# Operands of the expert up-projection matmuls: split float32r terms replaced by direct fp32 operands

A Trainium2 kernel in raw Bass, reviewed for correctness before it was run.

## The reference

~~~python
import numpy as np
import jax
import jax.numpy as jnp
def _softmax(x, axis=-1):
    return jax.nn.softmax(x, axis=axis)
def _gelu(x):
    return jax.nn.gelu(x, approximate=True)
def _silu(x):
    return jax.nn.silu(x)
def _sigmoid(x):
    return jax.nn.sigmoid(x)
def _layernorm(x, axis=-1, eps=1e-05):
    m = jnp.mean(x, axis=axis, keepdims=True)
    v = jnp.var(x, axis=axis, keepdims=True)
    return (x - m) / jnp.sqrt(v + eps)
def _scatter_add(tgt, idx, src, axis=0):
    return tgt.at[idx].add(src)
def _segment_sum(src, seg, n):
    return jax.ops.segment_sum(src, seg, n)
kernel_name = 'mk_adaln_attn_ffn_d1_seqx_r8_04c0f9'
def setup_inputs(seed: int=0):
    np.random.seed(seed)
    _w = jnp.asarray
    def _rec_inputs():
        import jax
        import jax.numpy as jnp
        _rk = jax.random.key(seed)
        x = -0.0003929 + 0.9999 * jax.random.normal(jax.random.fold_in(_rk, 1), (8, 128, 128), jnp.float32)
        _lenS = 128 - jax.random.randint(jax.random.fold_in(_rk, 7), (8,), 0, max(1, 128 // 4) + 1, jnp.int32)
        _lenS2 = 128 - jax.random.randint(jax.random.fold_in(_rk, 8), (8,), 0, max(1, 128 // 4) + 1, jnp.int32)
        itok_B_0_63 = jax.random.randint(jax.random.fold_in(_rk, 11), (8,), 0, 64, jnp.int32)
        condB_zX = jax.random.uniform(jax.random.fold_in(_rk, 12), (8,), jnp.float32, 0.0, 0.983423)
        condB_zY = jax.random.uniform(jax.random.fold_in(_rk, 13), (8,), jnp.float32, 0.0, 0.979075)
        condB_zR = jax.random.uniform(jax.random.fold_in(_rk, 14), (8,), jnp.float32, 0.0, 0.9968)
        return (x, itok_B_0_63, condB_zX, condB_zY, condB_zR)
    x, itok_B_0_63, condB_zX, condB_zY, condB_zR = _rec_inputs()
    def _L0_cond_setup():
        import jax, jax.numpy as jnp
        import numpy as np
        NUM_CATEGORIES = 64
        INPUT_DIM = 128
        HIDDEN_DIM = 128
        B = 32
        S = 64
        key = jax.random.key(seed)
        kx, kc, kw = jax.random.split(key, 3)
        x = jax.random.normal(kx, (B, S, INPUT_DIM), dtype=jnp.float32)
        cat_ids = jax.random.randint(kc, (B,), 0, NUM_CATEGORIES, dtype=jnp.int32)
        W = 0.02 * jax.random.normal(kw, (NUM_CATEGORIES, INPUT_DIM, HIDDEN_DIM), dtype=jnp.float32)
        b = jnp.zeros((NUM_CATEGORIES, HIDDEN_DIM), dtype=jnp.float32)
        return {'x': x, 'cat_ids': cat_ids, 'W': W, 'b': b}
    _L0_cond_all = _L0_cond_setup()
    _L0_cond_in = {k: v for k, v in _L0_cond_all.items() if k in ('W', 'b')}
    del _L0_cond_all
    def _L0_attn_setup():
        import jax, jax.numpy as jnp
        import numpy as np
        import math
        D_MODEL = 128
        N_HEADS = 16
        D_HEAD = D_MODEL // N_HEADS
        LSR_RANK = 32
        B, T = (4, 256)
        key = jax.random.key(seed)
        ks = jax.random.split(key, 11)
        s = 1.0 / math.sqrt(D_MODEL)
        x = jax.random.normal(ks[0], (B, T, D_MODEL), dtype=jnp.float32)
        Wq = jax.random.uniform(ks[1], (D_MODEL, D_MODEL), minval=-s, maxval=s)
        bq = jax.random.uniform(ks[2], (D_MODEL,), minval=-s, maxval=s)
        Wk = jax.random.uniform(ks[3], (D_MODEL, D_MODEL), minval=-s, maxval=s)
        bk = jax.random.uniform(ks[4], (D_MODEL,), minval=-s, maxval=s)
        Wv = jax.random.uniform(ks[5], (D_MODEL, D_MODEL), minval=-s, maxval=s)
        bv = jax.random.uniform(ks[6], (D_MODEL,), minval=-s, maxval=s)
        Wo = jax.random.uniform(ks[7], (D_MODEL, D_MODEL), minval=-s, maxval=s)
        bo = jax.random.uniform(ks[8], (D_MODEL,), minval=-s, maxval=s)
        Wq_lsr = jax.random.normal(ks[9], (N_HEADS, D_HEAD, LSR_RANK)) / math.sqrt(D_HEAD)
        Wk_lsr = jax.random.normal(ks[10], (N_HEADS, D_HEAD, LSR_RANK)) / math.sqrt(D_HEAD)
        return {'x': x, 'Wq': Wq, 'bq': bq, 'Wk': Wk, 'bk': bk, 'Wv': Wv, 'bv': bv, 'Wo': Wo, 'bo': bo, 'Wq_lsr': Wq_lsr, 'Wk_lsr': Wk_lsr}
    _L0_attn_all = _L0_attn_setup()
    _L0_attn_in = {k: v for k, v in _L0_attn_all.items() if k in ('Wq', 'bq', 'Wk', 'bk', 'Wv', 'bv', 'Wo', 'bo', 'Wq_lsr', 'Wk_lsr')}
    del _L0_attn_all
    def _L0_cond2_setup():
        import jax, jax.numpy as jnp
        import numpy as np
        key = jax.random.key(seed)
        k1, k2, k3, k4 = jax.random.split(key, 4)
        B, H, W = (64, 128, 128)
        return {'y': jax.random.uniform(k1, (B, H, W), dtype=jnp.float32), 'zX': jax.random.uniform(k2, (B, 1), dtype=jnp.float32), 'zY': jax.random.uniform(k3, (B, 1), dtype=jnp.float32), 'zR': jax.random.uniform(k4, (B, 1), dtype=jnp.float32), 'dx': 1, 'dy': 1}
    _L0_cond2_all = _L0_cond2_setup()
    _L0_cond2_in = {k: v for k, v in _L0_cond2_all.items() if k in ()}
    del _L0_cond2_all
    def _L0_ffn_setup():
        import jax, jax.numpy as jnp
        import numpy as np
        E = 8
        TOP_K = 2
        D = 128
        H = 2 * D
        key = jax.random.key(seed)
        k0, k1, k2, k3, k4 = jax.random.split(key, 5)
        scale = 0.02
        x = jax.random.normal(k0, (4, 256, D), dtype=jnp.float32)
        Wg = jax.random.normal(k1, (D, E), dtype=jnp.float32) * scale
        W1 = jax.random.normal(k2, (E, D, H), dtype=jnp.float32) * scale
        W2 = jax.random.normal(k3, (E, D, H), dtype=jnp.float32) * scale
        W3 = jax.random.normal(k4, (E, H, D), dtype=jnp.float32) * scale
        return {'x': x, 'Wg': Wg, 'W1': W1, 'W2': W2, 'W3': W3}
    _L0_ffn_all = _L0_ffn_setup()
    _L0_ffn_in = {k: v for k, v in _L0_ffn_all.items() if k in ('Wg', 'W1', 'W2', 'W3')}
    del _L0_ffn_all
    return {'x': x, 'itok_B_0_63': itok_B_0_63, 'condB_zX': condB_zX, 'condB_zY': condB_zY, 'condB_zR': condB_zR, 'L0_cond_W': _L0_cond_in['W'], 'L0_cond_b': _L0_cond_in['b'], 'L0_attn_Wq': _L0_attn_in['Wq'], 'L0_attn_bq': _L0_attn_in['bq'], 'L0_attn_Wk': _L0_attn_in['Wk'], 'L0_attn_bk': _L0_attn_in['bk'], 'L0_attn_Wv': _L0_attn_in['Wv'], 'L0_attn_bv': _L0_attn_in['bv'], 'L0_attn_Wo': _L0_attn_in['Wo'], 'L0_attn_bo': _L0_attn_in['bo'], 'L0_attn_Wq_lsr': _L0_attn_in['Wq_lsr'], 'L0_attn_Wk_lsr': _L0_attn_in['Wk_lsr'], 'L0_ffn_Wg': _L0_ffn_in['Wg'], 'L0_ffn_W1': _L0_ffn_in['W1'], 'L0_ffn_W2': _L0_ffn_in['W2'], 'L0_ffn_W3': _L0_ffn_in['W3']}
def reference(x, itok_B_0_63, condB_zX, condB_zY, condB_zR, L0_cond_W, L0_cond_b, L0_attn_Wq, L0_attn_bq, L0_attn_Wk, L0_attn_bk, L0_attn_Wv, L0_attn_bv, L0_attn_Wo, L0_attn_bo, L0_attn_Wq_lsr, L0_attn_Wk_lsr, L0_ffn_Wg, L0_ffn_W1, L0_ffn_W2, L0_ffn_W3):
    import jax
    import jax.numpy as jnp
    def _L0_cond_ref(x, cat_ids, W, b):
        import jax, jax.numpy as jnp
        import numpy as np
        NUM_CATEGORIES = 64
        INPUT_DIM = 128
        HIDDEN_DIM = 128
        B = 32
        S = 64
        selected_W = W[cat_ids]
        selected_b = b[cat_ids]
        out = jnp.einsum('bsd,bdh->bsh', x, selected_W) + selected_b[:, None, :]
        return out
    def _L0_attn_ref(x, Wq, bq, Wk, bk, Wv, bv, Wo, bo, Wq_lsr, Wk_lsr):
        import jax, jax.numpy as jnp
        import numpy as np
        import math
        D_MODEL = 128
        N_HEADS = 16
        D_HEAD = D_MODEL // N_HEADS
        LSR_RANK = 32
        B, T = (4, 256)
        Bq, Tq, _ = x.shape
        def split_heads(y):
            return y.reshape(Bq, Tq, N_HEADS, D_HEAD).transpose(0, 2, 1, 3)
        q = split_heads(x @ Wq.T + bq)
        k = split_heads(x @ Wk.T + bk)
        v = split_heads(x @ Wv.T + bv)
        q_lr = jnp.einsum('bhtd,hdr->bhtr', q, Wq_lsr)
        k_lr = jnp.einsum('bhtd,hdr->bhtr', k, Wk_lsr)
        scale = 1.0 / math.sqrt(max(LSR_RANK, 1))
        scores = jnp.einsum('bhir,bhjr->bhij', q_lr, k_lr) * scale
        causal_mask = jnp.triu(jnp.ones((Tq, Tq), dtype=bool), k=1)
        scores = jnp.where(causal_mask, jnp.float32(-jnp.inf), scores)
        attn = jax.nn.softmax(scores, axis=-1)
        y = jnp.einsum('bhij,bhjd->bhid', attn, v)
        y = y.transpose(0, 2, 1, 3).reshape(Bq, Tq, D_MODEL)
        return y @ Wo.T + bo
    def _L0_cond2_ref(y, zX, zY, zR, dx, dy):
        import jax, jax.numpy as jnp
        import numpy as np
        yp_x = jnp.pad(y, ((0, 0), (0, 0), (1, 1)), mode='reflect')
        lap_x = (yp_x[:, :, :-2] - 2.0 * y + yp_x[:, :, 2:]) / (dx * dx)
        yp_y = jnp.pad(y, ((0, 0), (1, 1), (0, 0)), mode='reflect')
        lap_y = (yp_y[:, :-2, :] - 2.0 * y + yp_y[:, 2:, :]) / (dy * dy)
        du_dt = zX[:, :, None] * lap_x + zY[:, :, None] * lap_y + zR[:, :, None] * y * (1.0 - y)
        return du_dt
    def _L0_ffn_ref(x, Wg, W1, W2, W3):
        import jax, jax.numpy as jnp
        import numpy as np
        E = 8
        TOP_K = 2
        D = 128
        H = 2 * D
        logits = jnp.einsum('bsd,de->bse', x, Wg)
        top_vals, top_idx = jax.lax.top_k(logits, TOP_K)
        probs = jax.nn.softmax(top_vals, axis=-1)
        onehot = jax.nn.one_hot(top_idx, E, dtype=x.dtype)
        weights = jnp.einsum('bsk,bske->bse', probs, onehot)
        out = jnp.zeros_like(x)
        for e in range(E):
            u = jnp.einsum('bsd,dh->bsh', x, W1[e])
            v = jnp.einsum('bsd,dh->bsh', x, W2[e])
            h = u * jax.nn.sigmoid(u) * v
            y = jnp.einsum('bsh,hd->bsd', h, W3[e])
            out = out + y * weights[..., e][..., None]
        return out
    x = x + _L0_attn_ref(_L0_cond_ref(x, itok_B_0_63, L0_cond_W, L0_cond_b), L0_attn_Wq, L0_attn_bq, L0_attn_Wk, L0_attn_bk, L0_attn_Wv, L0_attn_bv, L0_attn_Wo, L0_attn_bo, L0_attn_Wq_lsr, L0_attn_Wk_lsr)
    x = x + _L0_ffn_ref(_L0_cond2_ref(x, condB_zX[:, None], condB_zY[:, None], condB_zR[:, None], 1, 1), L0_ffn_Wg, L0_ffn_W1, L0_ffn_W2, L0_ffn_W3)
    return x
_drawn_inputs = setup_inputs
def setup_inputs(seed=0):
    import zlib
    import numpy as np
    out = dict(_drawn_inputs(seed))
    spreads = {'L0_cond_b': (0.0, 0.1)}
    factors = {'condB_zX': 2.922,
     'condB_zY': 4.148,
     'L0_cond_W': 3.619,
     'L0_attn_Wq': 8.0,
     'L0_attn_bq': 8.0,
     'L0_attn_Wk': 8.0,
     'L0_attn_bk': 8.0,
     'L0_attn_Wq_lsr': 8.0,
     'L0_attn_Wk_lsr': 8.0}
    for name, (base, spread) in spreads.items():
        noise = np.random.default_rng([zlib.crc32(name.encode()), seed]).standard_normal(out[name].shape)
        drawn = base * np.exp(spread * noise) if base else spread * noise
        out[name] = jnp.asarray(drawn.astype(out[name].dtype))
    for name, factor in factors.items():
        out[name] = (out[name] * factor).astype(out[name].dtype)
    return out
~~~

## The kernel before

This version passed the check below.

Parts that the change does not touch are left out, as marked.

~~~python
import concourse.bass as bass
from concourse import mybir
from contextlib import ExitStack
def adaln_attention_reaction_moe(
    nc: bass.Bass,
    x: bass.AP,
    category: bass.AP,
    coef_x: bass.AP,
    coef_y: bass.AP,
    coef_r: bass.AP,
    cond_w: bass.AP,
    cond_b: bass.AP,
    wq: bass.AP,
    bq: bass.AP,
    wk: bass.AP,
    bk: bass.AP,
    wv: bass.AP,
    bv: bass.AP,
    wo: bass.AP,
    bo: bass.AP,
    wq_lsr: bass.AP,
    wk_lsr: bass.AP,
# ... lines 23 to 27 left out
):
# ... lines 29 to 33 left out
    ALU = mybir.AluOpType
    ACT = mybir.ActivationFunctionType
    AX = mybir.AxisListType.X
    B, T, D = x.shape
    CATS = cond_w.shape[0]
    H, DH, RANK = wq_lsr.shape
    E, _, HID = w1.shape
    PAIRS = B // 2
    HALF = B // 2
    QR = 4
    QC = H // QR
    SLOTS = 2 * E
    GROUPS = 2 * QR
    SCALE = float(RANK) ** -0.5
    MASKED = -1e30
    assert D == T == H * DH == 128 and HID == 256 and B == 8 and QC == 4
    ctx = ExitStack()
    with ctx:
        def sb(name, shape, dt=F32):
            return ctx.enter_context(nc.sbuf_tensor(name, shape, dt))
        def pb(name):
            return ctx.enter_context(nc.psum_tensor(name, [128, 512], F32))
        def sem(name):
            return ctx.enter_context(nc.semaphore(name))
# ... lines 58 to 68 left out
        w_gate_sb = sb("w_gate_sb", [D, E])
        w12_nat = sb("w12_nat", [D, 2, E, HID])
        w3_sb = sb("w3_sb", [128, E, 2, D])
        ident = sb("ident", [128, 128])
# ... lines 73 to 113 left out
        du = sb("du", [T, 2, D])
        duT = sb("duT", [D, 2, T])
        duT_hi = sb("duT_hi", [D, 2 * T], F32R)
        duT_lo = sb("duT_lo", [D, 2 * T], F32R)
        logits = sb("logits", [T, 2, E])
        top8 = sb("top8", [T, 2, 8])
# ... lines 120 to 228 left out
        def _(sp):
# ... lines 230 to 237 left out
            for i, w in enumerate((w1, w2)):
                sp.dma_start(w12_nat[:, i, :, :], w.rearrange("e d h -> d e h")).then_inc(in_w12[i], 16)
            sp.dma_start(w3_sb[:, :, :, :], w3.rearrange("e (c h) d -> h e c d", c=2)).then_inc(in_w3, 16)
            with sp.Fori(0, PAIRS) as f:
# ... lines 242 to 246 left out
        def _(pool):
# ... lines 248 to 290 left out
            for q in range(QC):
                pool.wait_ge(hi_done, q + 1)
                pool.tensor_tensor(w12_lo[:, 1, 2 * q:2 * q + 2, :], w12_nat[:, 1, 2 * q:2 * q + 2, :],
                                   w12_hi[:, 1, 2 * q:2 * q + 2, :].bitcast(F32), ALU.subtract).then_inc(lo_done, 1)
            sides(0)
# ... lines 296 to 301 left out
        def _(act):
# ... lines 303 to 317 left out
            def exps(p, g):
                G = GROUPS * p + g
# ... lines 320 to 327 left out
            def copy_probsT(p, g):
                G = GROUPS * p + g
# ... lines 330 to 345 left out
            def copy_duT(p):
                act.wait_ge(duT_mm, p + 1)
                nc.scalar.activation(duT[:, :, :], ps_m[:, 0:2 * T].rearrange("d (b s) -> d b s", b=2), ACT.Copy)\
                    .then_inc(duT_cp, 1)
            def tanh_slot(f, s):
# ... lines 351 to 370 left out
            def round_w12(q):
                if q == 0:
                    act.wait_ge(in_w12[0], 16)
                    act.wait_ge(in_w12[1], 16)
                nc.scalar.activation(w12_hi[:, :, 2 * q:2 * q + 2, :], w12_nat[:, :, 2 * q:2 * q + 2, :], ACT.Copy)\
                    .then_inc(hi_done, 1)
            act.wait_ge(lsr_tr, 1)
# ... lines 378 to 415 left out
        def _(dve):
            def row_max(p, g):
                dve.wait_ge(s_done, GROUPS * p + g + 1)
                nc.vector.tensor_reduce(neg_max[:, g % 2, :], ps_s[g % 2][:, :].rearrange("i (c j) -> i c j", c=QC),
                                        AX, ALU.max, negate=True).then_inc(max_done, 1)
            def stage_pair(p, gone):
                if gone is not None:
# ... lines 423 to 473 left out
            def split_duT(p):
                if not isinstance(p, int):
                    dve.wait_ge(uv_done, SLOTS * p)
                dve.wait_ge(duT_cp, p + 1)
                flat = duT[:, :, :].rearrange("d b t -> d (b t)")
                nc.vector.tensor_copy(duT_hi[:, :], flat).then_inc(duh_cp, 1)
                dve.wait_ge(duh_cp, p + 1)
                nc.vector.tensor_tensor(duT_lo[:, :], flat, duT_hi[:, :].bitcast(F32), ALU.subtract)\
                    .then_inc(dul_cp, 1)
            def rank_experts(f):
# ... lines 484 to 518 left out
            def add_expert(f, e):
# ... lines 520 to 526 left out
                for b in range(2):
                    base = x1[:, b, 1:D + 1] if e == 0 else acc[:, b, :]
                    into = result[:, b, :] if e == E - 1 else acc[:, b, :]
                    last = nc.vector.scalar_tensor_tensor(into, ps_y[e % 2][:, D * b:D * b + D],
                                                          gates[:, b, e:e + 1], base, ALU.mult, ALU.add)
                last.then_inc(acc_done, 1)
# ... lines 533 to 543 left out
            def w1_rest(q):
                dve.wait_ge(hi_done, q + 1)
                nc.vector.tensor_tensor(w12_lo[:, 0, 2 * q:2 * q + 2, :], w12_nat[:, 0, 2 * q:2 * q + 2, :],
                                        w12_hi[:, 0, 2 * q:2 * q + 2, :].bitcast(F32), ALU.subtract)\
                    .then_inc(lo_done, 1)
# ... lines 549 to 552 left out
            dve.wait_ge(in_cond_b, 32)
            dve.wait_ge(c_iota, 2)
            nc.vector.tensor_copy(cat_f[:, :], cat_i[:, :]).then_inc(cast_done, 1)
            nc.vector.tensor_copy(part_f[:, :], part_i[:, :]).then_inc(cast_done, 1)
            nc.vector.tensor_copy(expert_f[:, :], expert_i[:, :]).then_inc(cast_done, 1)
            dve.wait_ge(cast_done, 3)
            nc.vector.tensor_scalar(onehot[:, :], cat_f[:, :], part_f[:, 0:1], None, ALU.is_equal)\
                .then_inc(onehot_done, 1)
            dve.wait_ge(proj_tr, 1)
            nc.vector.tensor_copy(proj_wT[:, :, :], ps_s[0][:, 0:384].rearrange("d (i h) -> d i h", i=3))\
                .then_inc(proj_cp, 1)
            dve.wait_ge(fold_mm, 1)
            dve.wait_ge(c_heads, 3)
            nc.vector.scalar_tensor_tensor(
                fold[:, :].rearrange("k (h d) -> k h d", h=H), ps_t[:, 0:128].rearrange("k (h d) -> k h d", h=H), SCALE,
                head_rows[:, :].rearrange("k (h a) -> k h a", a=1).to_broadcast([128, H, DH]), ALU.mult, ALU.mult)\
                .then_inc(fold_cp, 1)
            dve.wait_ge(cb_mm, 1)
            nc.vector.tensor_copy(cond_bias[:, :], ps_y[0][:, 0:B]).then_inc(cb_cp, 1)
            dve.wait_ge(cb_cp, 1)
            bias_h(0)
            dve.wait_ge(wk_mm, 1)
            nc.vector.tensor_copy(wkT[:, :], ps_y[1][:, 0:128]).then_inc(wk_cp, 1)
            nc.vector.tensor_copy(bk_fold[:, :], ps_y[1][:, 128:129]).then_inc(wk_cp, 1)
            dve.wait_ge(wk_cp, 2)
            bias_k(0)
            dve.wait_ge(k_cp, 1)
            dve.wait_ge(q_cp, 1)
            dve.wait_ge(v_cp, 1)
            dve.wait_ge(c_zero, 1)
            stage_pair(0, None)
            dve.wait_ge(in_coef, 48)
            def rows(i):
                return coef_rows[:, i, :].rearrange("t (p b) -> t p b", b=2)
            nc.vector.tensor_copy(coef[:, :, 0, :], rows(0)).then_inc(coef_done, 1)
            nc.vector.tensor_copy(coef[:, :, 1, :], rows(1)).then_inc(coef_done, 1)
            nc.vector.tensor_scalar(coef[:, :, 2, :], rows(2), -1.0, None, ALU.mult).then_inc(coef_done, 1)
            nc.vector.scalar_tensor_tensor(coef[:, :, 3, :], rows(0), -2.0, rows(2), ALU.mult, ALU.add)\
                .then_inc(coef_done, 1)
            fill = {1: [lambda: bias_h(1)], 3: [lambda: bias_k(1), lambda: copy_yraw(0, 0)],
                    4: [lambda: w1_rest(0)], 5: [lambda: w1_rest(1), lambda: copy_yraw(0, 0)],
                    6: [lambda: w1_rest(2)], 7: [lambda: w1_rest(3)]}
            fill[3] = fill[3][:1]
            for g in range(GROUPS):
                row_max(0, g)
                for step in fill.get(g, []):
                    step()
            copy_yraw(0, 1)
            invert_sums(0)
            norm_y(0)
            dve.wait_ge(k_cp, 2)
            dve.wait_ge(q_cp, 2)
            dve.wait_ge(v_cp, 2)
            stage_pair(1, 1)
            dve.wait_ge(xbo_done, 2)
            dve.wait_ge(coef_done, 4)
            first_residual(0)
            diffuse(0)
            split_duT(0)
            with dve.Fori(0, PAIRS - 1) as f:
                for s in range(SLOTS):
                    silu(f, s)
                    if s < GROUPS:
                        row_max(f + 1, s)
                    gate_hidden(f, s)
                    if s == 0:
                        rank_experts(f)
                    if s == 1:
                        weigh_experts(f)
                    if s >= 2 and s % 2 == 0:
                        add_expert(f, s // 2 - 1)
                    if s == 5:
                        copy_yraw(f + 1, 0)
                    if s == 9:
                        copy_yraw(f + 1, 1)
                        invert_sums(f + 1)
                    if s == 10:
                        norm_y(f + 1)
                        stage_pair((f + 2) % PAIRS, f + 2)
                    if s == 12:
                        first_residual(f + 1)
                    if s == 13:
                        diffuse(f + 1)
                    if s == 15:
                        split_duT(f + 1)
                add_expert(f, E - 1)
            for s in range(SLOTS):
                silu(PAIRS - 1, s)
                gate_hidden(PAIRS - 1, s)
                if s == 0:
                    rank_experts(PAIRS - 1)
                if s == 1:
                    weigh_experts(PAIRS - 1)
                if s >= 2 and s % 2 == 0:
                    add_expert(PAIRS - 1, s // 2 - 1)
            add_expert(PAIRS - 1, E - 1)
        @block.tensor
        def _(pe):
            mm = nc.tensor.matmul
            def transpose_x(half):
                pe.wait_ge(in_x[half], 16)
                if half:
                    pe.wait_ge(v_cp, half)
                for b in range(HALF):
                    last = nc.tensor.transpose(ps_uv[0][:, T * b:T * b + T], x_nat[:, HALF * half + b, :], ident[:, :])
                last.then_inc(xT_mm, 1)
            def condition(half):
                pe.wait_ge(xT_cp, half + 1)
                if half:
                    pe.wait_ge(hT_cp, half)
                for b in range(HALF):
                    pe.wait_ge(in_cond_w[HALF * half + b], 16)
                    last = mm(ps_uv[1][:, T * b:T * b + T], cond_w_sb[:, HALF * half + b, :],
                              xT[:, HALF * half + b, :], start=True, stop=True)
                last.then_inc(hT_mm, 1)
            def project_q(half):
                pe.wait_ge(hT_cp, half + 1)
                if half:
                    pe.wait_ge(q_cp, half)
                mm(ps_y[0][:, :], proj_wT[:, 0, :], hT[:, HALF * half:HALF * half + HALF, :],
                   start=True, stop=True).then_inc(q_mm, 1)
            def project_k(half):
                if half:
                    pe.wait_ge(k_cp, half)
                mm(ps_y[1][:, :], wkT[:, :], hT[:, HALF * half:HALF * half + HALF, :],
                   start=True, stop=True).then_inc(k_mm, 1)
            def project_v(half):
                pe.wait_ge(xT_cp, half + 1)
                for b in range(HALF):
                    last = mm(ps_uv[0][:, D * b:D * b + D], hT[:, HALF * half + b, :], proj_wT[:, 1, :],
                              start=True, stop=True)
                last.then_inc(v_mm, 1)
            def scores(p, g):
                G = GROUPS * p + g
                b, r = g // QR, g % QR
                pe.wait_ge(k_masked, QR * p + r + 1)
                if g >= 2 or not isinstance(p, int):
                    pe.wait_ge(exp_done, G - 1)
                mm(ps_s[g % 2][:, :], ident_b[:, :], causal_b[:, :, :], start=True, stop=False)
                mm(ps_s[g % 2][:, :], qk[:, 0, b, :], k_head[:, b, r, :, :], start=False, stop=True)\
                    .then_inc(s_done, 1)
            def transpose_probs(p, g):
                G = GROUPS * p + g
                pe.wait_ge(exp_done, G + 1)
                if g >= 1 or not isinstance(p, int):
                    pe.wait_ge(pT_cp, G)
                for c in range(QC):
                    last = nc.tensor.transpose(ps_t[:, T * c:T * c + T], probs[:, g % 2, c, :], ident[:, :])
                last.then_inc(pT_done, 1)
            def weigh_values(p, g):
                b, r = g // QR, g % QR
                pe.wait_ge(pT_cp, GROUPS * p + g + 1)
                if g == 0:
                    pe.wait_ge(v_staged, p + 1)
                    if not isinstance(p, int):
                        pe.wait_ge(top_done, p)
                if g == QR:
                    pe.wait_ge(yraw_cp, 2 * p + 1)
                for c in range(QC):
                    last = mm(ps_m[32 * c:32 * c + 32, T * b:T * b + T], v_pad[:, QC * b + c, 32 * r:32 * r + 32],
                              probsT[:, g % 2, c, :], start=r == 0, stop=r == QR - 1)
                last.then_inc(av_done, 1)
            def transpose_y(p):
                pe.wait_ge(yraw_cp, 2 * p + 2)
                for b in range(2):
                    last = nc.tensor.transpose(ps_m[:, D * b:D * b + D], yT_raw[:, b, :], ident[:, :])
                last.then_inc(ytr_done, 1)
            def transpose_y_back(p):
                pe.wait_ge(ynorm_done, p + 1)
                for b in range(2):
                    last = nc.tensor.transpose(ps_m[:, T * b:T * b + T], y_nat[:, b, :], ident[:, :])
                last.then_inc(yT_mm, 1)
            def project_out(p):
                pe.wait_ge(yT_cp, p + 1)
                for b in range(2):
                    last = mm(ps_m[:, D * b:D * b + D], yT[:, b, :], proj_wT[:, 2, :], start=True, stop=True)
                last.then_inc(o_done, 1)
            def laplace_tokens(p):
                pe.wait_ge(x1_done, p + 1)
                mm(ps_m[:, 0:2 * D], stencil[:, :], x1[:, :, 1:D + 1], start=True, stop=True).then_inc(lap_done, 1)
            def transpose_du(p):
                pe.wait_ge(du_done, p + 1)
                for b in range(2):
                    last = nc.tensor.transpose(ps_m[:, T * b:T * b + T], du[:, b, :], ident[:, :])
                last.then_inc(duT_mm, 1)
            def score_experts(p):
                pe.wait_ge(duT_cp, p + 1)
                for b in range(2):
                    last = mm(ps_m[:, E * b:E * b + E], duT[:, b, :], w_gate_sb[:, :], start=True, stop=True)
                last.then_inc(lg_mm, 1)
            def expert_up(f, s):
                e, c = s // 2, s % 2
                if s == 0:
                    pe.wait_ge(dul_cp, f + 1)
                if s >= 2:
                    pe.wait_ge(hid_done, SLOTS * f + s - 1)
                for i in range(2):
                    w_hi = w12_hi[:, i, e, 128 * c:128 * c + 128]
                    w_lo = w12_lo[:, i, e, 128 * c:128 * c + 128]
                    into = ps_uv[s % 2][:, 2 * T * i:2 * T * i + 2 * T]
                    mm(into, w_hi, duT_hi[:, :], start=True, stop=False)
                    mm(into, w_hi, duT_lo[:, :], start=False, stop=False)
                    last = mm(into, w_lo, duT_hi[:, :], start=False, stop=True)
                last.then_inc(uv_done, 1)
            def expert_down(f, s):
                e, c = s // 2, s % 2
                pe.wait_ge(hid_done, SLOTS * f + s + 1)
                if c == 0 and e >= 2:
                    pe.wait_ge(acc_done, E * f + e - 1)
                for b in range(2):
                    last = mm(ps_y[e % 2][:, D * b:D * b + D], hidden[:, s % 2, b, :], w3_sb[:, e, c, :],
                              start=c == 0 and b == 0, stop=c == 1, skip_group_check=True)
                last.then_inc(y_done, 1)
            pe.wait_ge(c_id, 2)
            pe.wait_ge(in_proj, 48)
            for i in range(3):
                last = nc.tensor.transpose(ps_s[0][:, 128 * i:128 * i + 128], proj_w[:, i, :], ident[:, :])
            last.then_inc(proj_tr, 1)
            pe.wait_ge(in_lsr, 32)
            for i in range(2):
                last = nc.tensor.transpose(ps_s[1][0:RANK, 128 * i:128 * i + 128], lsr_nat[:, i, :], ident[:, :])
            last.then_inc(lsr_tr, 1)
            transpose_x(0)
            pe.wait_ge(lsr_cp, 1)
            mm(ps_t[:, 0:128], lsrT[:, 1, :], lsrT[:, 0, :], start=True, stop=True).then_inc(fold_mm, 1)
            pe.wait_ge(onehot_done, 1)
            mm(ps_y[0][:, 0:B], cond_b_sb[:, :], onehot[:, :], start=True, stop=True).then_inc(cb_mm, 1)
            condition(0)
            pe.wait_ge(fold_cp, 1)
            pe.wait_ge(in_wk, 16)
            pe.wait_ge(in_cols, 48)
            mm(ps_y[1][:, 0:128], wk_nat[:, :], fold[:, :], start=True, stop=True)
            mm(ps_y[1][:, 128:129], fold[:, :], cols_in[:, 1:2], start=True, stop=True).then_inc(wk_mm, 1)
            pe.wait_ge(proj_cp, 1)
            pe.wait_ge(cb_cp, 1)
            project_q(0)
            pe.wait_ge(wk_cp, 2)
            project_k(0)
            project_v(0)
            pe.wait_ge(c_id, 3)
            pe.wait_ge(c_causal, 2)
            fill = {0: transpose_x, 1: condition, 2: project_q, 3: lambda half: (project_k(half), project_v(half))}
            for g in range(GROUPS + 2):
                if g < GROUPS:
                    scores(0, g)
                if 1 <= g <= GROUPS:
                    transpose_probs(0, g - 1)
                if g >= 2:
                    weigh_values(0, g - 2)
                if g in fill:
                    fill[g](1)
            transpose_y(0)
            transpose_y_back(0)
            project_out(0)
            pe.wait_ge(c_stencil, 6)
            laplace_tokens(0)
            transpose_du(0)
            pe.wait_ge(in_gate, 16)
            score_experts(0)
            pe.wait_ge(lo_done, 2 * QC)
            pe.wait_ge(in_w3, 16)
            with pe.Fori(0, PAIRS - 1) as f:
                for s in range(SLOTS):
                    expert_up(f, s)
                    if s < GROUPS:
                        scores(f + 1, s)
                    if s == SLOTS - 1:
                        score_experts(f + 1)
                    if s >= 1:
                        expert_down(f, s - 1)
                    if 1 <= s <= GROUPS:
                        transpose_probs(f + 1, s - 1)
                    if 2 <= s <= GROUPS + 1:
                        weigh_values(f + 1, s - 2)
                    if s == 10:
                        transpose_y(f + 1)
                    if s == 11:
                        transpose_y_back(f + 1)
                    if s == 12:
                        project_out(f + 1)
                    if s == 13:
                        laplace_tokens(f + 1)
                    if s == 14:
                        transpose_du(f + 1)
                expert_down(f, SLOTS - 1)
            for s in range(SLOTS):
                expert_up(PAIRS - 1, s)
                if s >= 1:
                    expert_down(PAIRS - 1, s - 1)
            expert_down(PAIRS - 1, SLOTS - 1)
_INS = ["x", "itok_B_0_63", "condB_zX", "condB_zY", "condB_zR", "L0_cond_W", "L0_cond_b", "L0_attn_Wq", "L0_attn_bq",
        "L0_attn_Wk", "L0_attn_bk", "L0_attn_Wv", "L0_attn_bv", "L0_attn_Wo", "L0_attn_bo", "L0_attn_Wq_lsr",
        "L0_attn_Wk_lsr", "L0_ffn_Wg", "L0_ffn_W1", "L0_ffn_W2", "L0_ffn_W3"]
_OUT = ((8, 128, 128), "float32")
def kernel(**inputs):
    import numpy as _np
    import concourse.bacc as _bacc
    from concourse import mybir as _mybir
    from concourse.bass_utils import run_bass_kernel_spmd as _run
    nc = _bacc.Bacc("TRN2", target_bir_lowering=False, num_devices=1)
    arrays, args = {}, []
    for name in _INS:
        a = _np.ascontiguousarray(inputs[name])
        arrays[f"in_{name}_dram"] = a
        args.append(nc.dram_tensor(f"in_{name}_dram", a.shape, _mybir.dt.from_np(a.dtype), kind="ExternalInput").ap())
    shape, dtype = _OUT
    args.append(nc.dram_tensor("out_dram", shape, _mybir.dt.from_np(_np.dtype(dtype)), kind="ExternalOutput").ap())
    adaln_attention_reaction_moe(nc, *args)
    r = _run(nc, [arrays], core_ids=[0])
    return r.results[0]["out_dram"]
~~~

## The change

The up-projection of each expert slot is computed directly from the original fp32 weights in `w12_nat` and the transposed reaction term in `duT`. One fp32 matmul per projection replaces the sum of three float32r products built from high and low parts. The result still lands in the same half of `ps_uv[s % 2]`, and `uv_done` still rises once per slot. The aim is a simpler inner product with full fp32 operands.

~~~diff
--- before.py
+++ after.py
@@ -749,11 +749,9 @@
                 for i in range(2):
                     w_hi = w12_hi[:, i, e, 128 * c:128 * c + 128]
                     w_lo = w12_lo[:, i, e, 128 * c:128 * c + 128]
                     into = ps_uv[s % 2][:, 2 * T * i:2 * T * i + 2 * T]
-                    mm(into, w_hi, duT_hi[:, :], start=True, stop=False)
-                    mm(into, w_hi, duT_lo[:, :], start=False, stop=False)
-                    last = mm(into, w_lo, duT_hi[:, :], start=False, stop=True)
+                    last = mm(into, w12_nat[:, i, e, 128 * c:128 * c + 128], duT[:, :, :], start=True, stop=True)
                 last.then_inc(uv_done, 1)
             def expert_down(f, s):
                 e, c = s // 2, s % 2
                 pe.wait_ge(hid_done, SLOTS * f + s + 1)
~~~

## The check

The check is the build for the chip, then a run in the instruction-level simulator with its race detector on. The run must end, and the outputs must be finite and agree with the reference within bounds. The ways it can end:

A. it passes
B. a data race: two accesses to the same memory (SBUF, PSUM or DRAM) that nothing orders, a PSUM bank conflict among them
C. a semaphore race: a wait that different increments can meet, or an increment or clear that is not ordered with a wait and can change what the wait sees
D. deadlock or hang: instructions wait on each other for ever, whether the build finds the cycle, the simulator stops, or the run times out
E. NaN or inf turns up in an output or on the way
F. wrong values: finite, but they differ from the reference by more than the check allows
G. a read of memory that was never written or still holds another tile's data, or an access out of bounds
H. the build refuses the kernel: no space, an operand or instruction that the hardware rules do not allow, or a check of the builder such as low-precision accumulation
I. the chip stops the program with an error

## The review, before the run

**What moved.** `expert_up` used to read `w12_hi`, `w12_lo`, `duT_hi` and `duT_lo`. It now reads `w12_nat` and `duT`. All semaphores are unchanged, so the question is whether the old ordering protects the new operands.

**`duT`, the riskiest buffer.** ScalarE writes it in `copy_duT(p)`, whose only visible wait is `act.wait_ge(duT_mm, p + 1)`. It used to have two readers. One is `score_experts` on TensorE. The other is `split_duT` on VectorE, which copies it into `duT_hi` and `duT_lo`.

The copies were guarded against reuse by `dve.wait_ge(uv_done, SLOTS * p)`. For p = f+1 this waits for all sixteen up-projections of pair f. `copy_duT` shows no such wait, because `expert_up` did not read `duT` before.

The TensorE order near the end of a trip is:
- s = 14: `expert_up(f, 14)`, `expert_down(f, 13)`, `transpose_du(f + 1)`, which raises `duT_mm` to f+2.
- s = 15: `expert_up(f, 15)`, then `score_experts(f + 1)`, which waits for `duT_cp >= f + 2`.

Matmuls complete in program order (the Trainium skill, "TensorE: Matmul & The Clock Gate"). So `duT_mm = f + 2` proves that slots 0 to 14 have finished reading `duT`. It proves nothing about slot 15, which is issued after the transpose.

The wait on `duT_cp` comes after `expert_up(f, 15)`, so it does not order that read either. At s = 15, `expert_up` waits only for `hid_done >= 16f + 14`, which has nothing to do with the copy.

The one thing that could save it is ScalarE's own order. If `copy_duT(f + 1)` follows `tanh_slot(f, 15)`, a wait there on `uv_done = 16f + 16` would cover slot 15. Those lines are left out, but the visible schedule argues against it.
- The TensorE steps just before are consumed in the same slot: laplace and diffuse at 13, `project_out` and `first_residual` at 12.
- The next TensorE step follows one slot later. A transpose at 14 and `score_experts` at 15 put the copy at 14.
- `score_experts` stands ahead of `expert_down(f, 14)`, which also suggests that `duT` is expected early.

With the copy in slot 14, ScalarE overwrites `duT` while `expert_up(f, 15)` may be streaming it. This can happen in trips f = 0, 1 and 2. Slot 15 is expert 7, second half, so its values could also mix pair f with pair f+1. The detector should report the unordered pair first.

**First fill of `duT`.** `score_experts(0)` waits for `duT_cp >= 1`, and `expert_up(0, 0)` waits for `dul_cp >= 1`, which follows `duT_cp`. Safe. The final pair has no later copy. Safe.

**`w12_nat`.** It is filled by DMA. ScalarE waits for both `in_w12` semaphores, then raises `hi_done`. GpSimd and VectorE wait on that and raise `lo_done` four times each. TensorE waits for `2 * QC` = 8 before the loop, so the load is ordered transitively. No later writer is visible.

**`ps_uv`.** The two groups occupy columns 0–255 and 256–511 of one bank. The second `start=True` clears written-bits across the bank, not data (the Trainium skill, "PSUM — Partial Sum Buffer"). The first group is already complete. Reuse is still guarded by `hid_done >= 16f + s - 1`. Safe.

**Counts.** `uv_done` rises once per slot, 16 per pair, as before. `duh_cp`, `dul_cp`, `hi_done` and `lo_done` keep their producers. The high and low tensors are written and no longer read by TensorE, which is harmless. No new wait exists, so no new deadlock does either.

**Shapes and types.** The weight slice is [128, 128]. `duT[:, :, :]` is [128, 2, 128] into [128, 256]; `project_q` likewise passes a 3-D moving operand to a 2-D output. `score_experts` already uses `duT` as an operand. The build should accept it.

**Numerics.** Unsplit fp32 operands should be at least as close as the three-term split. The gating path is untouched.

**Least trusted place:** the write in `copy_duT(f + 1)` against the read in `expert_up(f, 15)`.

A 19%, B 70%, C 1%, D 1%, E 1%, F 5%, G 1%, H 2%, I 0%.

Forecast: B

## The result

The version failed with a data race.

~~~text
RaceCondition: Single-core race (core 0)
WRITE(duT) without proper synchronization with prior op READ(duT) which is PE instruction #277, but this WRITE is only synchronized with PE instructions through #275.
Prior Instruction I-1685 :  PE Matmult out=[dt.float32@ps_uv1_set+256:[[512, 128], [1, 256]]] in=[dt.float32@duT_set:[[256, 128], [1, 256]], dt.float32@w12_nat_set+3968:[[4096, 128], [1, 128]]] start_tensor_calc=True stop_tensor_calc=True tile_size=(128, 128) tile_position=(0, 0)  update:S[uv_done]++1
Current Instruction I-601 : ACT Activation wait:S[duT_mm]>=R[Activation_tmp_580] out=[dt.float32@duT_set:[[256, 128], [1, 256]]] in=[dt.float32@ps_m_set:[[512, 128], [1, 256]], 0, 1, 0] func=ActivationFunctionType.Copy  update:S[duT_cp]++1
~~~

## The repair

A later version passed the same check. Against the failing version:

~~~diff
--- before.py
+++ after.py
@@ -339,18 +339,20 @@
             def reaction(p):
                 act.wait_ge(x1_done, p + 1)
                 act.wait_ge(coef_staged, p + 1)
                 for b in range(2):
                     last = nc.scalar.activation(react[:, b, :], x1[:, b, 1:D + 1], ACT.Identity,
                                                 scale=coef_p[:, 2, b:b + 1], bias=coef_p[:, 3, b:b + 1])
                 last.then_inc(react_done, 1)
             def copy_duT(p):
                 act.wait_ge(duT_mm, p + 1)
+                if not isinstance(p, int):
+                    act.wait_ge(uv_done, SLOTS * p)
                 nc.scalar.activation(duT[:, :, :], ps_m[:, 0:2 * T].rearrange("d (b s) -> d b s", b=2), ACT.Copy)\
                     .then_inc(duT_cp, 1)
             def tanh_slot(f, s):
                 act.wait_ge(uv_done, SLOTS * f + s + 1)
                 nc.scalar.activation(tanh_u[:, s % 2, :], ps_uv[s % 2][:, 0:2 * T], ACT.Tanh, scale=0.5)\
                     .then_inc(tanh_done, 1)
             def tanh_gap(f):
                 act.wait_ge(gap_done, f + 1)
                 nc.scalar.activation(gap_t[:, :], gap[:, :], ACT.Tanh, scale=0.5).then_inc(gap_tanh, 1)
~~~

## Why

**The fault.** The change gave `duT` a new reader without giving its writer a new wait. In the failing version `expert_up` reads `duT[:, :, :]` directly:

`last = mm(into, w12_nat[:, i, e, 128 * c:128 * c + 128], duT[:, :, :], start=True, stop=True)`

The writer is `copy_duT`. Before its ScalarE write it has one wait, `act.wait_ge(duT_mm, p + 1)`. Before the change TensorE read `duT` only in `score_experts`. The up-projections read `duT_hi` and `duT_lo`, and the rewrite of those was held by `dve.wait_ge(uv_done, SLOTS * p)` in `split_duT`. When the reads moved to `duT`, that guard stayed on the old buffers.

**Which read the tool names.** The read operand is `w12_nat_set+3968`. Per partition, `w12_nat` has index 2048·i + 256·e + 128·c. 3968 = 2048 + 7·256 + 128, so i = 1, e = 7, c = 1, which is slot 15. The output `ps_uv1_set+256` agrees: `s % 2` is 1, and 2·T·1 is 256.

**Which trip.** Counting one PE instruction per matmul or transpose, and none for waits, gives:
- prologue up to `project_v(0)`: 23
- attention of pair 0: 80, plus 14 from `fill`
- `transpose_y(0)` through `score_experts(0)`: 11, total 128
- trip f = 0 through `expert_up(0, 15)`: 32 up-projections, 28 down-projections, 80 for attention, 9 for `transpose_y` through `transpose_du`, total 149

128 + 149 = 277, the number in the message. The two matmuls of slot 15 are therefore #276 and #277, and #275 is the last transpose of `transpose_du(1)`, which raises `duT_mm` to 2.

**The order of events.** In trip 0, TensorE issues `transpose_du(1)` in slot 14 and then `expert_up(0, 15)`. ScalarE's `copy_duT(1)` waits for `duT_mm >= 2`, which proves PE progress to #275 only. Nothing makes it wait for #276 and #277. Later, `score_experts(1)` waits for `duT_cp`, but that orders the copy before the scoring, not slot 15 before the copy.

The line "only synchronized with PE instructions through #275" also shows that ScalarE had not waited for slot 15's `uv_done` before this write. So the copy does not follow `tanh_slot(0, 15)`.

**The repair.** The two added lines in `copy_duT` are the whole of it:

`if not isinstance(p, int):`
`act.wait_ge(uv_done, SLOTS * p)`

For p = f + 1 the wait is 16(f + 1). `uv_done` rises once per slot, on the second matmul of the slot, and matmuls complete in order. Reaching that count therefore means that every read of `duT` by the up-projections of trips 0 to f has finished. For the copy outside the loop, p is the integer 0 and no earlier up-projection exists.

This cures the hazard: it adds the missing ordering of write after read. It adds no cycle in the version that passed. On TensorE, `expert_up(f, 15)` stands before `score_experts(f + 1)`, so on that engine the increment the copy needs does not wait for the copy. `expert_up(f, 15)` also waits for `hid_done`, and the ScalarE order behind that count is left out; there the pass is the evidence.

All other lines of the printed hunk are context. The new operands of `expert_up` are unchanged by the repair.

**Not settled.** Why the tool named #277 rather than #276 is not shown, nor how far the output would have been wrong.

## On a chip

The fault could do harm on a chip: ScalarE and TensorE run independently, and nothing makes the copy wait for slot 15, so expert 7's second hidden half could be computed partly or wholly from the next pair's `duT`, with no error raised. This rests on the code and on the Trainium skill page "Trainium Architecture — The Big Picture", which calls unsynchronised concurrent access to the same memory a real hazard; whether the timing would strike was not run.

## The review in hindsight

The review was right in letter, buffer and slot. The deciding step was to list the readers of `duT` before and after the change and notice that the old reuse guard, `dve.wait_ge(uv_done, SLOTS * p)`, protected only the copies. It then turned `duT_mm = f + 2` into "slots 0 to 14 have finished", which is what the tool says with #275 against #277.

It also named a ScalarE order that would have closed the gap, the copy placed after `tanh_slot(f, 15)`. It judged that order unlikely from the TensorE schedule. The tool's message confirms that judgment, although it does not prove the exact slot of the copy.

No real flaw. The review said that the overwrite can happen in trips f = 0, 1 and 2, and the code has the same order in each; counting the matmuls and transposes shows that #277, the read the tool reported, falls in trip 0.

## What to carry to other kernels

When a change makes an instruction read a source buffer instead of a staged copy, the copy's reuse guard does not follow. List every writer of the source buffer and check that each one waits for the new reader's last use. In a loop, check the last slot of a trip against the next trip's refill, because a semaphore raised by an earlier instruction of the same engine proves nothing about reads issued after it. Here the missing wait was on the completion count of the reading instructions, taken by the writer before it writes; when adding such a wait, check also that the count can be reached without that write.
